# Output projection stage: two-buffer software pipeline across scalar, tensor and vector engines, with the X reload issued and awaited per batch

A Trainium2 kernel in raw Bass, reviewed for correctness before it was run.

## The reference

~~~python
import numpy as np
import jax
import jax.numpy as jnp
def _softmax(x, axis=-1):
    return jax.nn.softmax(x, axis=axis)
def _gelu(x):
    return jax.nn.gelu(x, approximate=True)
def _silu(x):
    return jax.nn.silu(x)
def _sigmoid(x):
    return jax.nn.sigmoid(x)
def _layernorm(x, axis=-1, eps=1e-05):
    m = jnp.mean(x, axis=axis, keepdims=True)
    v = jnp.var(x, axis=axis, keepdims=True)
    return (x - m) / jnp.sqrt(v + eps)
def _scatter_add(tgt, idx, src, axis=0):
    return tgt.at[idx].add(src)
def _segment_sum(src, seg, n):
    return jax.ops.segment_sum(src, seg, n)
kernel_name = 'mk_hybrid_d1_jaxref_r4_ee3ffe'
def setup_inputs(seed: int=0):
    np.random.seed(seed)
    _w = jnp.asarray
    def _L0_attn_a_setup():
        import jax, jax.numpy as jnp
        import numpy as np
        B, T, C, H = (2, 512, 256, 16)
        key = jax.random.key(seed)
        ks = jax.random.split(key, 6)
        x = jax.random.normal(ks[0], (B, T, C), dtype=jnp.float32)
        wq = jax.random.normal(ks[1], (C, H * 3), dtype=jnp.float32) * C ** (-0.5)
        wk = jax.random.normal(ks[2], (C, H * 3), dtype=jnp.float32) * C ** (-0.5)
        wv = jax.random.normal(ks[3], (C, C), dtype=jnp.float32) * C ** (-0.5)
        wo = jax.random.normal(ks[4], (C, C), dtype=jnp.float32) * C ** (-0.5)
        dirs = jax.random.normal(ks[5], (H, 3), dtype=jnp.float32)
        head_dirs = dirs / jnp.linalg.norm(dirs, axis=1, keepdims=True)
        scale = jnp.full((1,), 1.0 / np.sqrt(3.0), dtype=jnp.float32)
        return {'x': x, 'wq': wq, 'wk': wk, 'wv': wv, 'wo': wo, 'head_dirs': head_dirs, 'scale': scale}
    _L0_attn_a_in = _L0_attn_a_setup()
    def _L0_attn_b_setup():
        import jax, jax.numpy as jnp
        import numpy as np
        ALPHA = 1.2
        A = 1.0
        BANDWIDTH = 1.0
        D_INTRINSIC = 2
        SPHERE_RADIUS = 1.0
        NUM_HEADS = 16
        HIDDEN = 256
        HEAD_DIM = HIDDEN // NUM_HEADS
        EPS = 1e-07
        def _l2norm(t):
            n = jnp.sqrt(jnp.sum(t * t, axis=-1, keepdims=True))
            return t / jnp.maximum(n, 1e-12)
        key = jax.random.key(seed)
        k1, k2, k3, k4, k5 = jax.random.split(key, 5)
        B, S = (2, 512)
        scale = 0.02
        return {'x': jax.random.normal(k1, (B, S, HIDDEN), dtype=jnp.float32), 'w_qkv': jax.random.normal(k2, (3 * HIDDEN, HIDDEN), dtype=jnp.float32) * scale, 'b_qkv': jnp.zeros((3 * HIDDEN,), dtype=jnp.float32), 'w_out': jax.random.normal(k3, (HIDDEN, HIDDEN), dtype=jnp.float32) * scale, 'b_out': jnp.zeros((HIDDEN,), dtype=jnp.float32)}
    _L0_attn_b_in = _L0_attn_b_setup()
    def _L0_ffn_setup():
        import jax, jax.numpy as jnp
        import numpy as np
        B, S, H, E = (4, 512, 256, 8)
        key = jax.random.key(seed)
        k1, k2, k3 = jax.random.split(key, 3)
        scale_w = 1.0 / np.sqrt(H)
        return {'x': jax.random.normal(k1, (B, S, H), dtype=jnp.float32), 'router_w': jax.random.normal(k2, (H, E), dtype=jnp.float32) * scale_w, 'router_b': jnp.zeros((E,), dtype=jnp.float32), 'expert_w': jax.random.normal(k3, (E, H, H), dtype=jnp.float32) * scale_w, 'expert_b': jnp.zeros((E, H), dtype=jnp.float32)}
    _L0_ffn_in = _L0_ffn_setup()
    _d = {'L0_attn_a_x': _L0_attn_a_in['x'], 'L0_attn_a_wq': _L0_attn_a_in['wq'], 'L0_attn_a_wk': _L0_attn_a_in['wk'], 'L0_attn_a_wv': _L0_attn_a_in['wv'], 'L0_attn_a_wo': _L0_attn_a_in['wo'], 'L0_attn_a_head_dirs': _L0_attn_a_in['head_dirs'], 'L0_attn_a_scale': _L0_attn_a_in['scale'], 'L0_attn_b_w_qkv': _L0_attn_b_in['w_qkv'], 'L0_attn_b_b_qkv': _L0_attn_b_in['b_qkv'], 'L0_attn_b_w_out': _L0_attn_b_in['w_out'], 'L0_attn_b_b_out': _L0_attn_b_in['b_out'], 'L0_ffn_router_w': _L0_ffn_in['router_w'], 'L0_ffn_router_b': _L0_ffn_in['router_b'], 'L0_ffn_expert_w': _L0_ffn_in['expert_w'], 'L0_ffn_expert_b': _L0_ffn_in['expert_b']}
    _x0 = _d['L0_attn_a_x']
    _d['L0_attn_a_x'] = jax.random.normal(jax.random.fold_in(jax.random.key(seed), 1), (2, 2048, 256), dtype=_x0.dtype)
    del _x0
    return _d
def reference(L0_attn_a_x, L0_attn_a_wq, L0_attn_a_wk, L0_attn_a_wv, L0_attn_a_wo, L0_attn_a_head_dirs, L0_attn_a_scale, L0_attn_b_w_qkv, L0_attn_b_b_qkv, L0_attn_b_w_out, L0_attn_b_b_out, L0_ffn_router_w, L0_ffn_router_b, L0_ffn_expert_w, L0_ffn_expert_b):
    def _L0_attn_a_ref(x, wq, wk, wv, wo, head_dirs, scale):
        import jax, jax.numpy as jnp
        import numpy as np
        B, T, C, H = (2, 512, 256, 16)
        b, t, c = x.shape
        h = head_dirs.shape[0]
        hd = c // h
        q3 = (x @ wq).reshape(b, t, h, 3).transpose(0, 2, 1, 3)
        k3 = (x @ wk).reshape(b, t, h, 3).transpose(0, 2, 1, 3)
        v = (x @ wv).reshape(b, t, h, hd).transpose(0, 2, 1, 3)
        q_on_dir = jnp.einsum('bhtd,hd->bht', q3, head_dirs)
        k_on_dir = jnp.einsum('bhtd,hd->bht', k3, head_dirs)
        dot_scores = jnp.einsum('bhtd,bhsd->bhts', q3, k3) * scale
        geo_bias = q_on_dir[..., :, None] * k_on_dir[..., None, :]
        scores = dot_scores + geo_bias
        causal = jnp.tril(jnp.ones((t, t), dtype=bool))
        scores = jnp.where(causal, scores, -jnp.inf)
        attn = jax.nn.softmax(scores, axis=-1)
        out = jnp.einsum('bhts,bhsd->bhtd', attn, v)
        out = out.transpose(0, 2, 1, 3).reshape(b, t, c)
        return out @ wo
    def _L0_attn_b_ref(x, w_qkv, b_qkv, w_out, b_out):
        import jax, jax.numpy as jnp
        import numpy as np
        ALPHA = 1.2
        A = 1.0
        BANDWIDTH = 1.0
        D_INTRINSIC = 2
        SPHERE_RADIUS = 1.0
        NUM_HEADS = 16
        HIDDEN = 256
        HEAD_DIM = HIDDEN // NUM_HEADS
        EPS = 1e-07
        def _l2norm(t):
            n = jnp.sqrt(jnp.sum(t * t, axis=-1, keepdims=True))
            return t / jnp.maximum(n, 1e-12)
        B, S, H = x.shape
        qkv = x @ w_qkv.T + b_qkv
        q, k, v = jnp.split(qkv, 3, axis=-1)
        to_heads = lambda t: t.reshape(B, S, NUM_HEADS, HEAD_DIM).transpose(0, 2, 1, 3)
        q = _l2norm(to_heads(q))
        k = _l2norm(to_heads(k))
        v = to_heads(v)
        cos = jnp.einsum('bhsd,bhtd->bhst', q, k)
        g_dist = jnp.arccos(jnp.clip(cos, -1.0 + EPS, 1.0 - EPS)) * SPHERE_RADIUS
        attn_score = (1.0 + g_dist / BANDWIDTH ** 0.5) ** (-D_INTRINSIC - ALPHA)
        n_r = jnp.sum(attn_score, axis=-1)
        n_c = jnp.sum(attn_score, axis=-2)
        k_tilde = (n_r ** (-A))[..., :, None] * attn_score * (n_c ** (-A))[..., None, :]
        probs = k_tilde / jnp.maximum(jnp.sum(k_tilde, axis=-1, keepdims=True), 1e-12)
        out = jnp.einsum('bhst,bhtd->bhsd', probs, v)
        out = out.transpose(0, 2, 1, 3).reshape(B, S, H)
        return out @ w_out.T + b_out
    def _L0_ffn_ref(x, router_w, router_b, expert_w, expert_b):
        import jax, jax.numpy as jnp
        import numpy as np
        B, S, H, E = (4, 512, 256, 8)
        b, s, h = x.shape
        xt = x.reshape(b * s, h)
        logits = xt @ router_w + router_b
        probs = jax.nn.softmax(logits, axis=-1)
        gate = jnp.max(probs, axis=-1)
        idx = jnp.argmax(probs, axis=-1)
        out_all = jnp.einsum('th,ehd->ted', xt, expert_w) + expert_b[None, :, :]
        e_out = jnp.take_along_axis(out_all, idx[:, None, None], axis=1)[:, 0, :]
        y = gate[:, None] * e_out
        return y.reshape(b, s, h)
    x = L0_attn_a_x
    x = x + _L0_attn_a_ref(_layernorm(x, axis=-1), L0_attn_a_wq, L0_attn_a_wk, L0_attn_a_wv, L0_attn_a_wo, L0_attn_a_head_dirs, L0_attn_a_scale)
    x = x + _L0_ffn_ref(_layernorm(x, axis=-1), L0_ffn_router_w, L0_ffn_router_b, L0_ffn_expert_w, L0_ffn_expert_b)
    x = x + _L0_attn_b_ref(_layernorm(x, axis=-1), L0_attn_b_w_qkv, L0_attn_b_b_qkv, L0_attn_b_w_out, L0_attn_b_b_out)
    x = x + _L0_ffn_ref(_layernorm(x, axis=-1), L0_ffn_router_w, L0_ffn_router_b, L0_ffn_expert_w, L0_ffn_expert_b)
    return x
_drawn_inputs = setup_inputs
def setup_inputs(seed=0):
    import zlib
    import numpy as np
    out = dict(_drawn_inputs(seed))
    spreads = {'L0_attn_b_b_qkv': (0.0, 0.1),
     'L0_attn_b_b_out': (0.0, 0.1),
     'L0_ffn_router_b': (0.0, 0.1),
     'L0_ffn_expert_b': (0.0, 0.1)}
    factors = {'L0_attn_b_w_qkv': 3.267}
    for name, (base, spread) in spreads.items():
        noise = np.random.default_rng([zlib.crc32(name.encode()), seed]).standard_normal(out[name].shape)
        drawn = base * np.exp(spread * noise) if base else spread * noise
        out[name] = jnp.asarray(drawn.astype(out[name].dtype))
    for name, factor in factors.items():
        out[name] = (out[name] * factor).astype(out[name].dtype)
    return out
~~~

## The kernel before

This version passed the check below.

Parts that the change does not touch are left out, as marked.

~~~python
from contextlib import ExitStack
import numpy as np
import concourse.bass as bass
from concourse import mybir
F32 = mybir.dt.float32
BF16 = mybir.dt.bfloat16
ALU = mybir.AluOpType
ACT = mybir.ActivationFunctionType
AX = mybir.AxisListType.X
ds = bass.ds
P = 128
B, T, C, H = 2, 2048, 256, 16
HD = C // H
KC = C // P
NT = T // P
CH = 4
NCH = NT // CH
NTT = B * NT
CW = CH * P
NE = 8
BH = B * H
CHUNK_STEPS = 3
LN_EPS = 1e-5
MASKED = -1e30
BANK = 512
A_TERMS = [(0, 0), (0, 1), (0, 2), (1, 0), (1, 1), (2, 0)]
A_D = 4
A_ROWS = A_D * len(A_TERMS)
A_K = A_ROWS + 3
B_QRUNS = [(0, 3), (1, 3), (2, 2)]
B_KRUNS = [(0, 3), (0, 3), (0, 2)]
CLIP = 1.0 - 1e-7
POWER = -3.2
PAIRS = NT // 2
AHEAD = 5
LAG = 3
TURN_OUT_AT, TURN_MAX_AT, NORMALISE_AT = 2, 6, 14
PSC = 3
# ... lines 39 to 46 left out
def hybrid_kernel(nc, io, last_stage=99):
    with ExitStack() as whole:
        def sb(name, shape, dt=F32, ctx=whole):
            return ctx.enter_context(nc.sbuf_tensor(name, shape, dt))
        def ps(name, shape, dt=F32, ctx=whole):
            return ctx.enter_context(nc.psum_tensor(name, shape, dt))
        VO = sb("VO", [P, BH, NT, HD])
        MEAN = sb("MEAN", [P, NTT])
        RS = sb("RS", [P, NTT])
# ... lines 56 to 59 left out
        X = place_x("X")
        VO_tiles = VO[:].rearrange("p (b h) t d -> p b h t d", b=B)
        parts_a = {s: nc.dram_tensor(f"parts_a_{s}", [BH, len(A_TERMS), A_D, T], BF16).ap() for s in "qk"}
        parts_b = {s: nc.dram_tensor(f"parts_b_{s}", [BH, 3, HD, T], BF16).ap() for s in "qk"}
        x_kept = nc.dram_tensor("x_kept", [B, T, C], F32).ap()
# ... lines 65 to 82 left out
        def rstd_stage(name):
            with ExitStack() as ctx:
                rooted = ctx.enter_context(nc.semaphore(name + "_rooted"))
# ... lines 86 to 93 left out
        def load_stage():
            with ExitStack() as ctx:
                st = stats_scratch("ld", ctx)
                x_in = ctx.enter_context(nc.semaphore("x_in"))
                consts_in = ctx.enter_context(nc.semaphore("consts_in"))
                steps = ctx.enter_context(nc.semaphore("ld_steps"))
                with nc.Block() as block:
                    @block.sync
                    def _(sp):
                        for b in range(B):
                            sp.dma_start(X[:, b * NT:(b + 1) * NT, :],
                                         io["x"][b].rearrange("(t p) c -> p t c", p=P)).then_inc(x_in, 16)
                        sp.dma_start(identf[:], io["ident"]).then_inc(consts_in, 16)
                        sp.wait_ge(consts_in, 16)
                    @block.vector
# ... lines 109 to 112 left out
        def project_a_stage():
            with ExitStack() as ctx:
                def sem(name):
                    return ctx.enter_context(nc.semaphore("pa_" + name))
# ... lines 117 to 133 left out
                with nc.Block() as block:
                    @block.sync
                    def _(sp):
# ... lines 137 to 141 left out
                        with sp.Fori(0, B) as b:
                            with sp.Fori(0, NCH) as c:
                                sp.wait_ge(split, (b * NCH + c) * 3 + 3)
                                for s, half in (("q", 0), ("k", 1)):
                                    for j, terms in enumerate(A_TERMS):
                                        src = part[terms[half]][64 * half:64 * half + 64, :]
                                        dst = parts_a[s][ds(b * H, H), j, :, ds(c * CW, CW)]
                                        sp.dma_start(dst, src).then_inc(stored, 16)
                        sp.wait_ge(stored, B * NCH * n_store * 16)
                    @block.vector
# ... lines 152 to 169 left out
                    def _(act):
                        act.wait_ge(weights_in, 64)
                        with act.Fori(0, B * NCH) as n:
                            act.wait_ge(transposed, n + 1)
                            act.wait_ge(v_ready, n)
                            nc.scalar.activation(xnT[:], psT[:], ACT.Copy).then_inc(xnT_ready, 1)
                            act.wait_ge(z_ready, n + 1)
                            act.wait_ge(stored, n * (2 * len(A_TERMS) * 16))
                            nc.scalar.activation(z[:], psZ[:], ACT.Copy, scale=qscale[:]).then_inc(z_taken, 1)
                            act.wait_ge(z_taken, n * 3 + 1)
                            nc.scalar.activation(part[0][:], z[:], ACT.Copy).then_inc(z_taken, 1)
                            act.wait_ge(split, n * 3 + 1)
                            nc.scalar.activation(part[1][:], rest[:], ACT.Copy).then_inc(z_taken, 1)
                    @block.tensor
                    def _(pe):
                        pe.wait_ge(weights_in, 64)
                        with pe.Fori(0, B * NCH) as n:
# ... lines 187 to 204 left out
                            pe.wait_ge(z_taken, n * 3)
                            nc.tensor.matmul(psZ[:], spread[:], qk3[:], start=True, stop=True).then_inc(z_ready, 1)
        def head_out(head):
            return VO[:, ds(head, 1), :, :].rearrange("p a (m j) d -> p (a m) j d", j=CH)
# ... lines 209 to 215 left out
        def attention_a_stage():
# ... lines 217 to 220 left out
            with ExitStack() as ctx:
                def sem(name):
                    return ctx.enter_context(nc.semaphore("aa_" + name))
# ... lines 224 to 270 left out
                with nc.Block() as block:
                    @block.sync
                    def _(sp):
                        sp.dma_start(masks[:], io["masks"].rearrange("m p n -> p m n")).then_inc(masks_in, 16)
                        sp.wait_ge(cleared, 1)
                        def load(head, q, k, done):
                            for side, dst in (("q", q), ("k", k)):
                                src = parts_a[side][ds(head, 1)].rearrange("a e r t -> (a e r) t")
                                sp.dma_start(dst[0:A_ROWS, :], src).then_inc(done, 16)
                        def load_max(head, par):
                            sp.wait_ge(m_row, head + 1)
# ... lines 282 to 304 left out
                    def _(dve):
# ... lines 306 to 318 left out
                        nc.vector.tensor_copy(maskb[:], masks[:])
                        nc.vector.tensor_copy(identb[:], identf[:]).then_inc(consts, 1)
                        def normalise(head):
                            dve.wait_ge(u_turned, head + 1)
# ... lines 323 to 327 left out
                        def maxima(head, before=None):
                            for n, (i, c0, c1) in enumerate(units1):
                                dve.wait_ge(ready1, head * n1 + (n + 1))
                                nc.vector.tensor_reduce(pmax[:, c0 // BANK, i:i + 1], ps1[n % 2][:, 0:c1 - c0], AX,
                                                        ALU.max).then_inc(taken1, 1)
                                if n == NORMALISE_AT and before is not None:
                                    normalise(before)
# ... lines 335 to 351 left out
                    def _(pool):
                        pool.wait_ge(cleared, 1)
                        def copy_values(head, par):
                            src = VO[:, ds(head, 1), :, :].rearrange("p a t d -> p (a t) d")
                            nc.gpsimd.tensor_copy(vst[par][:, :, 0:HD], src).then_inc(v_copied, 1)
                        def split_max(head):
                            pool.wait_ge(max_steps, head * max_links + max_links)
# ... lines 359 to 379 left out
                    def _(act):
                        def copy_acc(head):
                            act.wait_ge(pv_done, head * NT + NT)
                            act.wait_ge(u_turned, head)
                            nc.scalar.activation(u[:], acc[:], ACT.Copy).then_inc(acc_copied, 1)
                        def copy_max_row(head):
                            act.wait_ge(m_turned, head + 1)
                            act.wait_ge(m_in, head * 16)
                            nc.scalar.activation(mrow[:], psM[0:3 * NT, :], ACT.Copy).then_inc(m_row, 1)
                        copy_max_row(0)
                        def step(s, par, half):
# ... lines 391 to 402 left out
                        copy_acc(BH - 1)
                    @block.tensor
                    def _(pe):
                        pe.wait_ge(consts, 1)
                        last_unit = {i: n for n, (i, _, _) in enumerate(units2)}
                        def masked(out, lhsT, rhs, mask):
                            if mask is None:
                                return nc.tensor.matmul(out, lhsT, rhs, start=True, stop=True)
                            nc.tensor.matmul(out, lhsT, rhs, start=True, stop=False)
                            cols, m = mask
                            return nc.tensor.matmul(cols, identb[:], maskb[:, m, :], start=False, stop=True)
                        def scores1(head, par, n):
                            i, c0, c1 = units1[n]
                            if not (isinstance(head, int) and head == 0 and n < 2):
                                pe.wait_ge(taken1, head * n1 + (n - 1))
                            out = ps1[n % 2][:, 0:c1 - c0]
                            mask = (out[:, c1 - c0 - P:], 0) if c1 == (i + 1) * P else None
                            masked(out, q1[par][:, i * P:(i + 1) * P], k1[par][:, c0:c1], mask).then_inc(ready1, 1)
                        def scores2(head, par, n):
# ... lines 422 to 425 left out
                            for b0 in range(base, c1, BANK):
                                a0 = max(b0, c0)
                                if a0 >= b0 + BANK:
                                    continue
                                out = ps2[n % 2][:, a0 - base:b0 + BANK - base]
                                mask = (out[:, 0:P], 1) if a0 == i * P else None
                                last = masked(out, k2[par][:, i * P:(i + 1) * P], q2[par][:, a0:b0 + BANK], mask)
                            last.then_inc(ready2, 1)
                        def product(head, par, i):
# ... lines 435 to 442 left out
                            last.then_inc(pv_done, 1)
                            return last
                        def turn_out(head):
                            pe.wait_ge(acc_copied, head + 1)
                            for m in range(CH):
                                last = nc.tensor.transpose(psT[:, m, :], u[:, m * P:(m + 1) * P], identf[:])
                            last.then_inc(u_turned, 1)
                        def turn_max(head):
                            pe.wait_ge(split, head * split_links + split_links)
                            nc.tensor.transpose(psM, mparts[:], identb[:]).then_inc(m_turned, 1)
                        for g in range(2):
                            pe.wait_ge(in1[g], 32)
                            for n in range(n1):
                                scores1(g, g, n)
                        turn_max(0)
                        def step(s, par, half):
                            pe.wait_ge(in2[par], half * 32 + 32)
                            pe.wait_ge(m_in, s * 16 + 16)
                            n = columns = 0
                            for m, (i, c0, c1) in enumerate(units2):
                                columns += c1 - c0
                                share = n1 * columns // sum(b - a for _, a, b in units2) if has_head(s, 2) else 0
                                if m == 0 and has_head(s, 2):
                                    pe.wait_ge(in1[par], half * 32 + 64)
                                scores2(s, par, m)
                                while n < (n + share + 1) // 2:
                                    scores1(s + 2, par, n)
                                    n += 1
                                if m == last_unit[i]:
                                    if i >= LAG:
                                        product(s, par, i - LAG)
                                    if i == TURN_OUT_AT and not at_first(s):
                                        pe.wait_ge(m_row, s + 1)
                                        turn_out(s - 1)
                                    if i == TURN_MAX_AT and has_head(s, 1):
                                        if at_first(s):
                                            pe.wait_ge(m_row, 1)
                                        else:
                                            pe.wait_ge(normalised, s)
                                        turn_max(s + 1)
                                while n < share:
                                    scores1(s + 2, par, n)
                                    n += 1
                            for i in range(NT - LAG, NT):
                                product(s, par, i)
                        all_steps(pe, step)
                        pe.wait_ge(normalised, BH - 1)
                        turn_out(BH - 1)
        def out_project_stage(name, w_name, b_name, load_x=False):
            with ExitStack() as ctx:
                def sem(n):
                    return ctx.enter_context(nc.semaphore(f"{name}_{n}"))
                w = sb(f"{name}_w", [P, KC, C], ctx=ctx)
                bias = sb(f"{name}_bias", [P, C], ctx=ctx)
                gathered = sb(f"{name}_gathered", [P, CH, C], ctx=ctx)
                oT = sb(f"{name}_oT", [P, KC, CW], ctx=ctx)
                st = stats_scratch(name, ctx)
                psT = ps(f"{name}_psT", [P, KC, CW], ctx=ctx)
                psY = ps(f"{name}_psY", [P, CH, C], ctx=ctx)
                w_in, by_token, turned, oT_ready = sem("w_in"), sem("by_token"), sem("turned"), sem("oT_ready")
                y_ready, added, stat_steps, x_back = sem("y_ready"), sem("added"), sem("stat_steps"), sem("x_back")
                n_in = 16 + (16 if b_name else 0)
                with nc.Block() as block:
                    @block.sync
                    def _(sp):
                        sp.dma_start(w[:], io[w_name].rearrange("(k p) n -> p k n", p=P)).then_inc(w_in, 16)
                        if b_name:
                            sp.dma_start(bias[:], io[b_name]).then_inc(w_in, 16)
                        if load_x:
                            for n in range(B * NCH):
                                b, t0 = n // NCH, n % NCH * CW
                                sp.dma_start(X[:, n * CH:(n + 1) * CH, :],
                                             x_kept[b, t0:t0 + CW, :].rearrange("(t p) c -> p t c", p=P)).then_inc(x_back, 16)
                    @block.scalar
                    def _(act):
                        with act.Fori(0, B) as b:
                            with act.Fori(0, NCH) as c:
                                n = b * NCH + c
                                act.wait_ge(turned, n)
                                for t in range(CH):
                                    src = VO_tiles[:, ds(b, 1), :, ds(c * CH + t, 1), :].rearrange("p a h t d -> p (a h) (t d)")
                                    last = nc.scalar.activation(gathered[:, t, :].rearrange("p (h d) -> p h d", h=H), src, ACT.Copy)
                                last.then_inc(by_token, 1)
                    @block.tensor
                    def _(pe):
                        pe.wait_ge(w_in, n_in)
                        with pe.Fori(0, B * NCH) as n:
                            pe.wait_ge(by_token, n + 1)
                            pe.wait_ge(oT_ready, n)
                            for t in range(CH):
                                for k in range(KC):
                                    last = nc.tensor.transpose(psT[:, k, t * P:(t + 1) * P], gathered[:, t, k * P:(k + 1) * P], identf[:])
                            last.then_inc(turned, 1)
                            pe.wait_ge(oT_ready, n + 1)
                            pe.wait_ge(added, n)
                            for t in range(CH):
                                for k in range(KC):
                                    last = nc.tensor.matmul(psY[:, t, :], oT[:, k, t * P:(t + 1) * P], w[:, k, :],
                                                            start=(k == 0), stop=(k == KC - 1))
                            last.then_inc(y_ready, 1)
                    @block.vector
                    def _(dve):
                        dve.wait_ge(w_in, n_in)
                        with dve.Fori(0, B * NCH) as n:
                            per_chunk = CHUNK_STEPS + (1 if b_name else 0)
                            link = Linked(dve, stat_steps, n * per_chunk)
                            x_chunk = X[:, ds(n * CH, CH), :]
                            dve.wait_ge(turned, n + 1)
                            dve.wait_ge(y_ready, n)
                            nc.vector.tensor_copy(oT[:], psT[:]).then_inc(oT_ready, 1)
                            if load_x:
                                dve.wait_ge(x_back, B * NCH * 16)
                            if b_name:
                                link(nc.vector.tensor_tensor(x_chunk, x_chunk, bias[:].unsqueeze(1).broadcast_to([P, CH, C]), ALU.add))
                            dve.wait_ge(y_ready, n + 1)
                            nc.vector.tensor_tensor(x_chunk, psY[:], x_chunk, ALU.add).then_inc(added, 1)
                            dve.wait_ge(added, n + 1)
                            chunk_stats(link, n, st)
        def ffn_stage(name):
            HALF = NE // 2
            with ExitStack() as ctx:
                def sem(n):
                    return ctx.enter_context(nc.semaphore(f"{name}_{n}"))
                ew = sb(f"{name}_ew", [P, KC, NE, C], ctx=ctx)
                eb = sb(f"{name}_eb", [NE, C], ctx=ctx)
                rw = sb(f"{name}_rw", [P, KC, NE], ctx=ctx)
                rb = sb(f"{name}_rb", [P, NE], ctx=ctx)
                countdown = sb(f"{name}_countdown", [P, NE], ctx=ctx)
                xn = sb(f"{name}_xn", [P, CH, C], ctx=ctx)
                xnT = [sb(f"{name}_xnT{i}", [P, KC, CW], ctx=ctx) for i in range(2)]
                logit = sb(f"{name}_logit", [P, CH, NE], ctx=ctx)
                prob = sb(f"{name}_prob", [P, CH, NE], ctx=ctx)
                hit = sb(f"{name}_hit", [P, CH, NE], ctx=ctx)
                gate = sb(f"{name}_gate", [P, CH, NE], ctx=ctx)
                top = sb(f"{name}_top", [P, CH], ctx=ctx)
                total = sb(f"{name}_total", [P, CH], ctx=ctx)
                gateT = sb(f"{name}_gateT", [NE, CH, P], ctx=ctx)
                st = stats_scratch(name, ctx)
                psT = ps(f"{name}_psT", [P, KC, CW], ctx=ctx)
                psL = psT[:, 0, 0:CH * NE].rearrange("p (t e) -> p t e", e=NE)
                psG = psT[0:NE, 1, :].rearrange("p (t n) -> p t n", t=CH)
                psB = ps(f"{name}_psB", [P, CH, C], ctx=ctx)
                psE = [ps(f"{name}_psE{i}", [P, HALF, C], ctx=ctx) for i in range(2)]
                w_in, normed, turned, xnT_ready = sem("w_in"), sem("normed"), sem("turned"), sem("xnT_ready")
                logits_ready, shifted, exped = sem("logits_ready"), sem("shifted"), sem("exped")
                gated, gates_turned, gateT_ready = sem("gated"), sem("gates_turned"), sem("gateT_ready")
                bias_ready, e_ready = sem("bias_ready"), sem("e_ready")
                router_steps, x_steps = sem("router_steps"), sem("x_steps")
                n_chunks, units = B * NCH, 2 * CH
                router_links, x_links = 10, 1 + CH * NE + CHUNK_STEPS
                def used_at(u):
                    return HALF * (u % units + 1) + (1 if u % units >= 2 else 0) - (x_links if u < 0 else 0)
                def over_experts(ap):
                    return ap.unsqueeze(2).broadcast_to([P, CH, NE])
                def over_tokens(ap):
                    return ap.unsqueeze(1).broadcast_to([P, CH, NE])
                with nc.Block() as block:
                    @block.sync
                    def _(sp):
                        for k in range(KC):
                            sp.dma_start(ew[:, k, :, :], io["expert_w"][:, k * P:(k + 1) * P, :].rearrange("e p d -> p e d")).then_inc(w_in, 16)
                        sp.dma_start(eb[:], io["expert_b"]).then_inc(w_in, 16)
                        sp.dma_start(rw[:], io["router_w"].rearrange("(k p) n -> p k n", p=P)).then_inc(w_in, 16)
                        sp.dma_start(rb[:], io["router_b"]).then_inc(w_in, 16)
                        sp.dma_start(countdown[:], io["countdown"]).then_inc(w_in, 16)
                    @block.scalar
                    def _(act):
                        def copy_turned(n, par):
                            act.wait_ge(turned, n + 1)
                            nc.scalar.activation(xnT[par][:], psT[:], ACT.Copy).then_inc(xnT_ready, 1)
                        def chunk(n, par, more):
                            act.wait_ge(shifted, n + 1)
                            nc.scalar.activation(prob[:], logit[:], ACT.Exp).then_inc(exped, 1)
                            act.wait_ge(gates_turned, n + 1)
                            nc.scalar.activation(gateT[:], psG, ACT.Copy).then_inc(gateT_ready, 1)
                            if more:
                                copy_turned(n + 1, 1 - par)
                        copy_turned(0, 0)
                        with act.Fori(0, n_chunks // 2 - 1) as k:
                            for par in range(2):
                                chunk(k * 2 + par, par, True)
                        chunk(n_chunks - 2, 0, True)
                        chunk(n_chunks - 1, 1, False)
                    @block.tensor
                    def _(pe):
                        pe.wait_ge(w_in, 96)
                        def turn(n):
                            for t in range(CH):
                                pe.wait_ge(normed, n * CH + (t + 1))
                                for k in range(KC):
                                    last = nc.tensor.transpose(psT[:, k, t * P:(t + 1) * P], xn[:, t, k * P:(k + 1) * P], identf[:])
                            last.then_inc(turned, 1)
                        def expert_unit(n, par, u):
                            t, half = u // 2, u % 2
                            if not (isinstance(n, int) and n == 0 and u < 2):
                                pe.wait_ge(x_steps, n * x_links + used_at(u - 2))
                            for pair in range(0, HALF, 2):
                                for k in range(KC):
                                    e = half * HALF + pair
                                    last = nc.tensor.matmul(psE[u % 2][:, pair:pair + 2, :], xnT[par][:, k, t * P:(t + 1) * P],
                                                            ew[:, k, e:e + 2, :], start=(k == 0), stop=(k == KC - 1))
                            last.then_inc(e_ready, 1)
                        def chunk(n, par, more):
                            pe.wait_ge(xnT_ready, n + 1)
                            for t in range(CH):
                                for k in range(KC):
                                    last = nc.tensor.matmul(psL[:, t, :], xnT[par][:, k, t * P:(t + 1) * P], rw[:, k, :],
                                                            start=(k == 0), stop=(k == KC - 1))
                            last.then_inc(logits_ready, 1)
# ... lines 652 to 654 left out
                            for t in range(CH):
                                last = nc.tensor.transpose(psG[:, t, :], gate[:, t, :], identf[:])
                            last.then_inc(gates_turned, 1)
                            expert_unit(n, par, 2)
                            pe.wait_ge(gateT_ready, n + 1)
                            for t in range(CH):
                                last = nc.tensor.matmul(psB[:, t, :], gateT[:, t, :], eb[:], start=True, stop=True)
                            last.then_inc(bias_ready, 1)
                            for u in range(3, units):
# ... lines 664 to 668 left out
                        chunk(1, 1, True)
                        with pe.Fori(1, n_chunks // 2 - 1) as k:
                            for par in range(2):
                                chunk(k * 2 + par, par, True)
# ... lines 673 to 675 left out
                    def _(dve):
                        dve.wait_ge(w_in, 96)
                        def normalise(n):
                            dve.wait_ge(turned, n)
                            for t in range(CH):
                                normalise_tile(xn[:, t, :], n * CH + t).then_inc(normed, 1)
                        def route(n):
                            link = Linked(dve, router_steps, n * router_links)
                            dve.wait_ge(logits_ready, n + 1)
                            link(nc.vector.tensor_tensor(logit[:], psL, over_tokens(rb[:]), ALU.add))
# ... lines 686 to 720 left out
        def project_b_stage():
            with ExitStack() as ctx:
                def sem(name):
                    return ctx.enter_context(nc.semaphore("pb_" + name))
                HB = 2 * C // P
# ... lines 726 to 748 left out
                with nc.Block() as block:
                    @block.sync
                    def _(sp):
                        sp.dma_start(w[:], io["w_qkv"].rearrange("(k p) n -> p k n", p=P)).then_inc(w_in, 16)
                        sp.dma_start(bias[:], io["b_qkv"]).then_inc(w_in, 16)
                        for b in range(B):
                            sp.dma_start(x_kept[b].rearrange("(t p) c -> p t c", p=P), X[:, b * NT:(b + 1) * NT, :]).then_inc(x_stored, 16)
                        with sp.Fori(0, B) as b:
                            with sp.Fori(0, NCH) as c:
# ... lines 758 to 767 left out
                    def _(act):
                        def beside(b, front, back):
                            if front is not None:
                                n = b * NCH + front
                                act.wait_ge(turned, n + 1)
                                nc.scalar.activation(xnT[:], psT[:], ACT.Copy).then_inc(xnT_ready, 1)
                            if back is not None:
                                m = b * NCH + back
# ... lines 776 to 778 left out
                                act.wait_ge(stored, m * (n_stores * 16))
                                nc.scalar.activation(part[0][:], psR[:], ACT.Copy).then_inc(high, 1)
                            if front is not None:
                                act.wait_ge(qk_taken, n * CH + CH)
                                act.wait_ge(summed, n)
                                nc.scalar.activation(square[:], qk[front % 2][:], ACT.Square).then_inc(squared, 1)
                            if back is not None:
                                act.wait_ge(rested, m + 1)
                                nc.scalar.activation(part[1][:], rest[:], ACT.Copy).then_inc(mid, 1)
                        batches(act, beside)
                    @block.gpsimd
# ... lines 790 to 794 left out
                    def _(pe):
                        pe.wait_ge(w_in, 32)
                        def beside(b, front, back):
                            if front is not None:
                                n = b * NCH + front
                                pe.wait_ge(v_taken, n * CH)
                                for t in range(CH):
                                    pe.wait_ge(normed, n * CH + (t + 1))
                                    for k in range(KC):
                                        last = nc.tensor.transpose(psT[:, k, t * P:(t + 1) * P], xn[:, t, k * P:(k + 1) * P], identf[:])
                                last.then_inc(turned, 1)
                                pe.wait_ge(xnT_ready, n + 1)
                                for t in range(CH):
                                    pe.wait_ge(qk_taken, n * CH + max(t - 1, 0))
                                    for k in range(KC):
                                        last = nc.tensor.matmul(psQK[t % 2][:], xnT[:, k, t * P:(t + 1) * P], w[:, k, 0:2 * C],
# ... lines 811 to 830 left out
                    def _(dve):
                        dve.wait_ge(w_in, 32)
                        def beside(b, front, back):
                            if front is not None:
                                n = b * NCH + front
                                dve.wait_ge(turned, n)
                                for t in range(CH):
                                    normalise_tile(xn[:, t, :], n * CH + t).then_inc(normed, 1)
# ... lines 839 to 841 left out
                            if front is not None:
                                dve.wait_ge(unit_turned, b * NCH + (front - 1 if front > 0 else 0))
                                for t in range(CH):
                                    dve.wait_ge(qk_ready, n * CH + (t + 1))
                                    nc.vector.tensor_tensor(qk[front % 2][:, t, :], psQK[t % 2][:], bias[:, 0:2 * C], ALU.add).then_inc(qk_taken, 1)
                            if back is not None:
                                dve.wait_ge(high, m + 1)
                                dve.wait_ge(low, m)
                                nc.vector.tensor_tensor(rest[:], psR[:], part[0][:], ALU.subtract).then_inc(rested, 1)
                            if front is not None:
                                dve.wait_ge(v_ready, n + 1)
                                for t in range(CH):
                                    dst = VO_tiles[:, ds(b, 1), :, front * CH + t, :].rearrange("p a h d -> p (a h) d")
                                    nc.vector.tensor_tensor(dst, psV[:, t, :].rearrange("p (h d) -> p h d", h=H),
                                                            bias[:, 2 * C:].rearrange("p (h d) -> p h d", h=H), ALU.add).then_inc(v_taken, 1)
                        def unit_vectors(n, qk):
                            link = Linked(dve, norm_steps, n * 2)
                            dve.wait_ge(squared, n + 1)
                            dve.wait_ge(unit_ready, n)
                            nc.vector.tensor_reduce(norm[:], square[:].rearrange("p t (h d) -> p (t h) d", d=HD), AX, ALU.add).then_inc(summed, 1)
                            dve.wait_ge(rooted, n + 1)
                            link(nc.vector.tensor_scalar(norm[:], norm[:], 1e-12, None, ALU.max))
# ... lines 864 to 868 left out
        def attention_b_stage():
            UNIT = 2 * BANK
# ... lines 871 to 876 left out
            with ExitStack() as ctx:
                def sem(name):
                    return ctx.enter_context(nc.semaphore("ab_" + name))
# ... lines 880 to 911 left out
                with nc.Block() as block:
                    @block.sync
                    def _(sp):
                        def load(head):
                            row = 0
                            for part, terms in q_runs:
                                src = parts_b["q"][ds(head, 1), part].broadcast_to([terms, HD, T])
                                sp.dma_start(qs[row:row + terms * HD, :],
                                             src).then_inc(stacks_in, 16)
                                row += terms * HD
                            row = 0
                            for terms in k_runs:
                                src = parts_b["k"][ds(head, 1), 0:terms].rearrange("a e d t -> (a e d) t")
                                sp.dma_start(ks[row:row + terms * HD, :], src).then_inc(stacks_in, 16)
                                row += terms * HD
                        sp.wait_ge(cleared, 2)
# ... lines 928 to 986 left out
                    def _(dve):
# ... lines 988 to 991 left out
                        nc.vector.memset(qs[K1:K1 + 32, :], 1.0)
                        nc.vector.tensor_scalar(two[:], identf[:], TWO8, None, ALU.mult).then_inc(cleared, 1)
                        def clip_pair(head, p):
                            for m in range(per_pair):
# ... lines 996 to 998 left out
                                nc.vector.tensor_scalar(f[:, i, q0:q0 + UNIT], psC[n % PSC][:], CLIP, -CLIP,
                                                        ALU.min, ALU.max).then_inc(c_taken, 1)
                            dve.wait_ge(c_taken, head_units(head) + (p + 1) * per_pair)
                            pair = f[:, 2 * p:2 * p + 2, :]
# ... lines 1003 to 1087 left out
        for n, stage in enumerate(stages):
            if n <= last_stage:
# ... lines 1090 to 1092 left out
                if stage is attention_b_stage:
                    X = place_x("X_again")
        with ExitStack() as ctx:
            out_done = ctx.enter_context(nc.semaphore("out_done"))
# ... lines 1097 to 1132 left out
def program(nc, arrays, last_stage=99):
    io = {n: nc.dram_tensor(f"in_{n}", a.shape, mybir.dt.from_np(a.dtype), kind="ExternalInput").ap()
          for n, a in arrays.items()}
    io["out"] = nc.dram_tensor("out_0", (B, T, C), F32, kind="ExternalOutput").ap()
# ... lines 1137 to 1146 left out
~~~

## The change

The output projection used to handle one chunk of four token tiles at a time, so gather, transpose, copy, matmul and residual add waited on each other every trip. This version gives `gathered`, `oT`, `psT` and `psY` two buffers each, unrolls the four chunks of a batch inside a loop over batches, and runs the front of chunk c ahead of the back of chunk c - 1. The reload of X after the second attention becomes one large DMA per batch instead of eight. The vector engine waits only for the batch it is about to update, so the first batch can start while the second is still loading.

~~~diff
--- before.py
+++ after.py
@@ -493,72 +493,90 @@
                 def sem(n):
                     return ctx.enter_context(nc.semaphore(f"{name}_{n}"))
                 w = sb(f"{name}_w", [P, KC, C], ctx=ctx)
                 bias = sb(f"{name}_bias", [P, C], ctx=ctx)
-                gathered = sb(f"{name}_gathered", [P, CH, C], ctx=ctx)
-                oT = sb(f"{name}_oT", [P, KC, CW], ctx=ctx)
+                gathered = [sb(f"{name}_gathered{i}", [P, CH, C], ctx=ctx) for i in range(2)]
+                oT = [sb(f"{name}_oT{i}", [P, KC, CW], ctx=ctx) for i in range(2)]
                 st = stats_scratch(name, ctx)
-                psT = ps(f"{name}_psT", [P, KC, CW], ctx=ctx)
-                psY = ps(f"{name}_psY", [P, CH, C], ctx=ctx)
+                psT = [ps(f"{name}_psT{i}", [P, KC, CW], ctx=ctx) for i in range(2)]
+                psY = [ps(f"{name}_psY{i}", [P, CH, C], ctx=ctx) for i in range(2)]
                 w_in, by_token, turned, oT_ready = sem("w_in"), sem("by_token"), sem("turned"), sem("oT_ready")
                 y_ready, added, stat_steps, x_back = sem("y_ready"), sem("added"), sem("stat_steps"), sem("x_back")
                 n_in = 16 + (16 if b_name else 0)
+                def two_before(b, c):
+                    return b * NCH + max(c - 1, 0)
                 with nc.Block() as block:
                     @block.sync
                     def _(sp):
                         sp.dma_start(w[:], io[w_name].rearrange("(k p) n -> p k n", p=P)).then_inc(w_in, 16)
                         if b_name:
                             sp.dma_start(bias[:], io[b_name]).then_inc(w_in, 16)
                         if load_x:
-                            for n in range(B * NCH):
-                                b, t0 = n // NCH, n % NCH * CW
-                                sp.dma_start(X[:, n * CH:(n + 1) * CH, :],
-                                             x_kept[b, t0:t0 + CW, :].rearrange("(t p) c -> p t c", p=P)).then_inc(x_back, 16)
+                            for b in range(B):
+                                sp.dma_start(X[:, b * NT:(b + 1) * NT, :], x_kept[b].rearrange("(t p) c -> p t c", p=P)).then_inc(x_back, 16)
                     @block.scalar
                     def _(act):
+                        def gather(b, c):
+                            act.wait_ge(turned, two_before(b, c))
+                            for t in range(CH):
+                                src = VO_tiles[:, ds(b, 1), :, c * CH + t, :].rearrange("p a h d -> p (a h) d")
+                                last = nc.scalar.activation(gathered[c % 2][:, t, :].rearrange("p (h d) -> p h d", h=H), src, ACT.Copy)
+                            last.then_inc(by_token, 1)
                         with act.Fori(0, B) as b:
-                            with act.Fori(0, NCH) as c:
-                                n = b * NCH + c
-                                act.wait_ge(turned, n)
-                                for t in range(CH):
-                                    src = VO_tiles[:, ds(b, 1), :, ds(c * CH + t, 1), :].rearrange("p a h t d -> p (a h) (t d)")
-                                    last = nc.scalar.activation(gathered[:, t, :].rearrange("p (h d) -> p h d", h=H), src, ACT.Copy)
-                                last.then_inc(by_token, 1)
+                            for c in range(NCH):
+                                gather(b, c)
                     @block.tensor
                     def _(pe):
-                        pe.wait_ge(w_in, n_in)
-                        with pe.Fori(0, B * NCH) as n:
+                        def front(b, c):
+                            n, par = b * NCH + c, c % 2
+                            pe.wait_ge(oT_ready, two_before(b, c))
                             pe.wait_ge(by_token, n + 1)
-                            pe.wait_ge(oT_ready, n)
                             for t in range(CH):
                                 for k in range(KC):
-                                    last = nc.tensor.transpose(psT[:, k, t * P:(t + 1) * P], gathered[:, t, k * P:(k + 1) * P], identf[:])
+                                    last = nc.tensor.transpose(psT[par][:, k, t * P:(t + 1) * P], gathered[par][:, t, k * P:(k + 1) * P], identf[:])
                             last.then_inc(turned, 1)
+                        def back(b, c):
+                            n, par = b * NCH + c, c % 2
+                            pe.wait_ge(added, two_before(b, c))
                             pe.wait_ge(oT_ready, n + 1)
-                            pe.wait_ge(added, n)
                             for t in range(CH):
                                 for k in range(KC):
-                                    last = nc.tensor.matmul(psY[:, t, :], oT[:, k, t * P:(t + 1) * P], w[:, k, :],
+                                    last = nc.tensor.matmul(psY[par][:, t, :], oT[par][:, k, t * P:(t + 1) * P], w[:, k, :],
                                                             start=(k == 0), stop=(k == KC - 1))
                             last.then_inc(y_ready, 1)
+                        pe.wait_ge(w_in, n_in)
+                        with pe.Fori(0, B) as b:
+                            front(b, 0)
+                            for c in range(1, NCH):
+                                front(b, c)
+                                back(b, c - 1)
+                            back(b, NCH - 1)
                     @block.vector
                     def _(dve):
-                        dve.wait_ge(w_in, n_in)
-                        with dve.Fori(0, B * NCH) as n:
-                            per_chunk = CHUNK_STEPS + (1 if b_name else 0)
-                            link = Linked(dve, stat_steps, n * per_chunk)
+                        def front(b, c):
+                            n, par = b * NCH + c, c % 2
+                            dve.wait_ge(y_ready, two_before(b, c))
+                            dve.wait_ge(turned, n + 1)
+                            nc.vector.tensor_copy(oT[par][:], psT[par][:]).then_inc(oT_ready, 1)
+                        def back(b, c):
+                            n = b * NCH + c
+                            link = Linked(dve, stat_steps, n * (CHUNK_STEPS + (1 if b_name else 0)))
                             x_chunk = X[:, ds(n * CH, CH), :]
-                            dve.wait_ge(turned, n + 1)
-                            dve.wait_ge(y_ready, n)
-                            nc.vector.tensor_copy(oT[:], psT[:]).then_inc(oT_ready, 1)
-                            if load_x:
-                                dve.wait_ge(x_back, B * NCH * 16)
                             if b_name:
                                 link(nc.vector.tensor_tensor(x_chunk, x_chunk, bias[:].unsqueeze(1).broadcast_to([P, CH, C]), ALU.add))
                             dve.wait_ge(y_ready, n + 1)
-                            nc.vector.tensor_tensor(x_chunk, psY[:], x_chunk, ALU.add).then_inc(added, 1)
+                            nc.vector.tensor_tensor(x_chunk, psY[c % 2][:], x_chunk, ALU.add).then_inc(added, 1)
                             dve.wait_ge(added, n + 1)
                             chunk_stats(link, n, st)
+                        dve.wait_ge(w_in, n_in)
+                        with dve.Fori(0, B) as b:
+                            front(b, 0)
+                            if load_x:
+                                dve.wait_ge(x_back, b * 16 + 16)
+                            for c in range(1, NCH):
+                                front(b, c)
+                                back(b, c - 1)
+                            back(b, NCH - 1)
         def ffn_stage(name):
             HALF = NE // 2
             with ExitStack() as ctx:
                 def sem(n):
~~~

## The check

The check is the build for the chip, then a run in the instruction-level simulator with its race detector on. The run must end, and the outputs must be finite and agree with the reference within bounds. The ways it can end:

A. it passes
B. a data race: two accesses to the same memory (SBUF, PSUM or DRAM) that nothing orders, a PSUM bank conflict among them
C. a semaphore race: a wait that different increments can meet, or an increment or clear that is not ordered with a wait and can change what the wait sees
D. deadlock or hang: instructions wait on each other for ever, whether the build finds the cycle, the simulator stops, or the run times out
E. NaN or inf turns up in an output or on the way
F. wrong values: finite, but they differ from the reference by more than the check allows
G. a read of memory that was never written or still holds another tile's data, or an access out of bounds
H. the build refuses the kernel: no space, an operand or instruction that the hardware rules do not allow, or a check of the builder such as low-precision accumulation
I. the chip stops the program with an error

## The review, before the run

**X reload and `x_back` (highest risk).** With `load_x`, the sync engine issues two DMAs back to back, both ending in `.then_inc(x_back, 16)`. Nothing stands between them, so both are in flight together.

The vector engine waits with `dve.wait_ge(x_back, b * 16 + 16)`, which is 16 for batch 0 and 32 for batch 1. The old code waited for `B * NCH * 16`, the total of all its DMAs, and only a total is unambiguous when nothing stands between the DMAs.

The Trainium skill's page "DMA: Bandwidth & Descriptors" says that each participating DMA engine posts its own +1 and that DMAs from one issuing engine do not complete in FIFO order. Here the partition dimension of 128 is outermost, so each DMA runs on 16 engines. If eight engines finish their shares of both transfers first, `x_back` reads 16 while the other eight shares of batch 0 are still missing.

So the wait for 16 can be met by increments of either DMA. If it passes early, the bias add in `back(0, 0)` reads and writes `X[:, 0:4, :]` under the incoming write. Each transfer is 2 MiB, so an overlap with the wait is realistic. The wait for 32 is sound.

Other visible code avoids this shape. `w_in` is awaited at its total, `in1` and `in2` are split by parity, and `m_in` has one load outstanding. A detector of ambiguous waits should object here before any value goes wrong.

**Buffer reuse.** `two_before(b, c)` is `b * 4 + max(c - 1, 0)`.
- For c = 2 and 3 it demands chunk n - 2 finished, which is count n - 1.
- For c = 1 the last user of buffer 1 is chunk 3 of the previous batch, and count 4b covers it.
- For c = 0 the last user is chunk 2 of the previous batch, and 4b is one stricter than needed.

Each guard names the right consumer:
- `gathered` is freed by `turned`, incremented on the last transpose.
- `psT` is freed by `oT_ready`.
- `oT` is freed by `y_ready`, on the last matmul.
- `psY` is freed by `added`.

The matching data waits (`by_token`, `turned`, `oT_ready`, `y_ready`) are all at n + 1. Safe.

**Deadlock.** The tensor and vector engines both run f0, f1, b0, f2, b1, f3, b2, b3.
- Tensor f2 needs `oT_ready` 1, from vector f0.
- Vector f2 needs `y_ready` 1, from tensor b0, which precedes tensor f2.
- Tensor b2 needs `added` 1, from vector b0.
- Vector f3 needs `y_ready` 2, from tensor b1.
- Tensor b3 needs `added` 2, from vector b1.

At the batch edge, every 4b count comes from work earlier in each engine's program. There is no cycle, and each semaphore gains 8 over the stage.

**PSUM.** Each `psT` is 2 x 512 fp32, two banks, and each `psY` is 4 x 256 fp32, two banks. The total is eight banks, exactly full. `ffn_stage` already allocates eight beside its own `stats_scratch`, so no other PSUM is held. The two buffers lie in different banks, so the tensor engine writing one while the vector engine reads the other does not collide. Accumulation groups that share a `psY` bank run one after another.

**SBUF and shapes.** The extra buffers add 8 KiB per partition, half of `ffn_stage`'s `ew` alone. `VO_tiles[:, ds(b, 1), :, c * CH + t, :]` has the same form that `project_b_stage` uses. The batch reload covers the same tiles as before and mirrors the `x_kept` store.

**Vector chain.** The `Linked` base is still n times the steps per chunk, with n in order. The residual add is followed by a wait on `added` before `chunk_stats`. The back steps stay serial, so `st` has one user at a time.

**Numerics.** Operations, operands and dtypes are unchanged.

**Least trusted place:** the partial wait on `x_back` shared by two outstanding DMAs. The remaining doubt is whether the detector treats two DMAs of one queue as ordered.

Chances: A 0.25, B 0.08, C 0.60, D 0.02, E 0.01, F 0.01, G 0.01, H 0.02, I 0.00.

Forecast: C.

## The result

The version failed with a semaphore race.

~~~text
SemaphoreRace: DVE (I-8652) waits for semaphore $208 ob_x_back >= 16, which can be met by SP (I-8399) (incremented it to 16) and also by SP (I-8400) (incremented it to 32): on hardware the wait may pass after either.
~~~

## The repair

A later version passed the same check. Against the failing version:

~~~diff
--- before.py
+++ after.py
@@ -565,19 +565,19 @@
                                 link(nc.vector.tensor_tensor(x_chunk, x_chunk, bias[:].unsqueeze(1).broadcast_to([P, CH, C]), ALU.add))
                             dve.wait_ge(y_ready, n + 1)
                             nc.vector.tensor_tensor(x_chunk, psY[c % 2][:], x_chunk, ALU.add).then_inc(added, 1)
                             dve.wait_ge(added, n + 1)
                             chunk_stats(link, n, st)
                         dve.wait_ge(w_in, n_in)
                         with dve.Fori(0, B) as b:
                             front(b, 0)
                             if load_x:
-                                dve.wait_ge(x_back, b * 16 + 16)
+                                dve.wait_ge(x_back, B * 16)
                             for c in range(1, NCH):
                                 front(b, c)
                                 back(b, c - 1)
                             back(b, NCH - 1)
         def ffn_stage(name):
             HALF = NE // 2
             with ExitStack() as ctx:
                 def sem(n):
                     return ctx.enter_context(nc.semaphore(f"{name}_{n}"))
~~~

## Why

**The fault.** With `load_x`, the sync engine issues two loads in a Python loop, `for b in range(B)`. Each load ends in `.then_inc(x_back, 16)`, and nothing makes the second wait for the first. The vector engine then waits, once per trip of `dve.Fori(0, B)`:

`dve.wait_ge(x_back, b * 16 + 16)`

In trip b = 0 the value is 16, and in trip b = 1 it is 32. The tool names a wait for `>= 16`, so it is the wait of trip 0. The two SP instructions it lists, at 16 and at 32, are the two loads.

**The arithmetic.** Two loads of 16 give a total of 32. The wait for 32 needs all of it, so it can pass only when both loads are complete. The wait for 16 needs half, and nothing says which half.

The checker lets either load supply that half. On a chip, eight engine completions from each load could supply it. The tool counts the increments in issue order (16, then 32), but says that the wait may pass after either one. A count of 16 therefore does not show that batch 0 of X has landed.

The old code put eight loads on the same semaphore with no wait between them, and it passed. Its one threshold was `B * NCH * 16` = 128, the total. Sharing the semaphore is therefore not the fault. The partial threshold on shared increments is.

No other wait covers the gap. `turned`, `y_ready` and `added` order the path from `VO` through PSUM, and none of them follows the load of X. After an early pass, `back(0, 0)` updates `X[:, ds(n * CH, CH), :]` in place.

**The repair.** The only changed line is `dve.wait_ge(x_back, B * 16)`, so both trips now wait for 32. Every increment must have arrived before the first update of X, and in trip 1 the wait is already met.

This is a cure and does not merely quiet the checker: at the total, all the data of both loads is in SBUF. The price is that batch 0 now waits for the load of batch 1 as well.

The repair leaves the double buffers, `two_before`, the front and back order of the engines and the two larger loads as they were. The version with them passed, so none of them caused the failure.

A repair that keeps the per-batch start would give each load its own semaphore and wait for 16 on the matching one. Since `b` is a loop register, the loop over batches could be written out in Python for that. Not run.

**Not settled.** The message says what the wait could accept. It does not show that the wait passed early in the simulated run, or that any value of X was wrong. It also does not show whether a data race on X would have been reported next.

## On a chip

It can do harm on a chip: the wait may pass while parts of batch 0 are still in flight, so the update may use old bytes, or a late write may replace an updated chunk with the kept X. This rests on the Trainium skill's page "DMA: Bandwidth & Descriptors", which reports stale reads on trn2 when two DMAs in flight shared one semaphore. This kernel has no chip run shown, so how often it would happen is unknown.

## The review in hindsight

The review was right, and it named the line, the semaphore and the letter. The deciding step was to set the new threshold beside the old one: "The old code waited for `B * NCH * 16`, the total of all its DMAs, and only a total is unambiguous when nothing stands between the DMAs." From there it worked out the count of 16 as eight engines finishing both transfers, and it separated the unsound wait for 16 from the sound wait for 32. The tool's message names the wait for 16, and the version that waits for 32 passed.

Its open doubt was whether the detector treats two DMAs of one queue as ordered. The result answers that: both loads come from SP, and the detector still accepts either as meeting the wait.

Its walk through the pipeline guards, the deadlock order and the PSUM banks also held, since the repaired version kept all of that and passed.

## What to carry to other kernels

When a change splits one wait for all loads into a wait per piece, check whether the pieces still share a semaphore while in flight together. A threshold below the total of the outstanding DMA increments does not say which DMA has landed, even when one engine issued them in order. Wait for the total, as the passing version does, or follow the skill's rule of one semaphore per in-flight buffer.
